# A change to a kernel

A Trainium2 kernel in raw Bass. Each change is traced through the code before it is run; then its result is given, and at the end why.

## The inputs

The reference program's inputs, by name, type and shape:

~~~text
L0_attn_x: float32 [16, 512, 128]
L0_attn_ln_g: float32 [128]
L0_attn_ln_b: float32 [128]
L0_attn_Wq: float32 [128, 128]
L0_attn_bq: float32 [128]
L0_attn_Wk: float32 [128, 128]
L0_attn_bk: float32 [128]
L0_attn_Wv: float32 [128, 128]
L0_attn_bv: float32 [128]
L0_attn_Wp: float32 [128, 128]
L0_attn_Wo: float32 [128, 128]
L0_attn_bo: float32 [128]
L0_attn_u_bias: float32 [16, 8]
L0_attn_v_bias: float32 [16, 8]
L0_ffn_k0: bool [256, 512]
L0_ffn_k1: bool [512, 512]
L0_ffn_k2: bool [512, 128]
L0_ffn_s0: float32 []
L0_ffn_s1: float32 []
L0_ffn_s2: float32 []
~~~

## The kernel

This version passes the check below. Parts that the changes do not touch are left out, as marked.

~~~python
from contextlib import ExitStack
import concourse.bass as bass
from concourse import mybir
ALU = mybir.AluOpType
ACT = mybir.ActivationFunctionType
F32 = mybir.dt.float32
F32R = mybir.dt.float32r
U8 = mybir.dt.uint8
P = 128
EPS = 1e-5
GROUP = 4
ROWS = 26
def attention_mlp(nc, x, consts, stack_w, wp, pe_t, k0, k1, k2, out):
    B, S, D = x.shape
    H, DH = 16, 8
    assert D == P and H * DH == P and S == 512 and k0.shape[1] == S
    NT = S // P
    UNITS = B * H
    GROUPS = H // GROUP
    F1, F2 = k0.shape[1], k1.shape[1]
    C1, C2 = F1 // P, F2 // P
    SCALE = float(DH) ** -0.5
    PITCH = S + 1
    SHIFT_H = 8
    CONTENT_LAG = 6
    TURN_H = 2 * CONTENT_LAG + 5
    VALUES_H = TURN_H + 1
    N_X = 4
    N_POS = 4
    N_SC = 6
    N_SHIFT = 6
    N_PT = 4
    N_ACT = 3
    shift = nc.dram_tensor("shift", [N_SHIFT, S * PITCH], F32, kind="Internal").ap()
    with ExitStack() as ctx:
        def sb(name, shape, dt=F32):
            return ctx.enter_context(nc.sbuf_tensor(name, shape, dt))
        def psum(name, shape):
            return ctx.enter_context(nc.psum_tensor(name, shape, F32))
        def sem(name):
            return ctx.enter_context(nc.semaphore(name))
        c_sb = sb("c_sb", [P, consts.shape[1]])
        at = [0]
        def const(width):
            at[0] += width
            return c_sb[:, at[0] - width:at[0]]
        id_sb = const(P)
        cols = const(8)
        G, BB, BO, S0, S1, S2, LOW_Q, LOW_K = (cols[:, i:i + 1] for i in range(8))
        bv_row = const(D)
        w_sb = {n: const(D) for n in ("v", "o")}
        bias_q = const(GROUPS)
        bk_rows = const(GROUPS * DH).rearrange("p (g d) -> p g d", d=DH)
        uk_rows = const(GROUPS * DH).rearrange("p (g d) -> p g d", d=DH)
        u_all = const(D).rearrange("p (h d) -> p h d", d=DH)
        v_all = const(D).rearrange("p (h d) -> p h d", d=DH)
        assert at[0] == consts.shape[1]
        stack_w_sb = sb("stack_w_sb", [P, 2, GROUPS * P])
        wq, wk = stack_w_sb[:, 0, :], stack_w_sb[:, 1, :]
        bias_k = sb("bias_k", [P, GROUPS])
        biased = sb("biased", [P, H, DH])
        by_bias = sb("by_bias", [P, 2, H])
        bk_uk = sb("bk_uk", [P, GROUPS, DH])
        col2 = sb("col2", [P, 2])
        w0 = sb("w0", [P, F1], F32R)
        w1 = sb("w1", [P, C1, F2], F32R)
        w2 = sb("w2", [P, C2, D], F32R)
# ... lines 68 to 76 left out
        z_t = sb("z_t", [P, S])
        z_q = sb("z_q", [P, S])
        QS = sb("q_stack", [P, GROUPS, S], F32R)
        KS = sb("k_stack", [P, GROUPS, S], F32R)
        PS = sb("p_stack", [P, GROUPS, S], F32R)
        v_sb = sb("v_sb", [P, 2, NT, H, DH + 1])
        pos_sb = sb("pos_sb", [P, N_POS, NT, PITCH])
        sc_sb = sb("sc_sb", [P, N_SC, NT, S])
# ... lines 85 to 90 left out
        wp_sb, pe_sb = o_t, heads[:, :, :, :].rearrange("p t h d -> p (t h d)")
# ... lines 92 to 100 left out
        ps_con = psum("ps_con", [P, 2, S])
        ps_pt = psum("ps_pt", [P, 2, S])
        ps_av = psum("ps_av", [P, 4, P])
        ps_job = psum("ps_job", [P, S])
        s_c = sem("s_c")
        s_w = sem("s_w")
        s_wb = sem("s_wb")
        s_ones = sem("s_ones")
        s_bias = sem("s_bias")
        s_wf = sem("s_wf")
        s_x = [sem(f"s_x{i}") for i in range(N_X)]
        s_chain = sem("s_chain")
        s_pool = sem("s_pool")
        s_bn = sem("s_bn")
        s_st = sem("s_st")
        s_rstd = sem("s_rstd")
        s_zt = sem("s_zt")
        s_x1, s_z = sem("s_x1n"), sem("s_z")
        s_job = sem("s_job")
        s_jev = sem("s_jev")
        s_hl = sem("s_hl")
        s_qs, s_ks, s_ps = sem("s_qs"), sem("s_ks"), sem("s_ps")
        s_pos, s_con = sem("s_pos"), sem("s_con")
# ... lines 124 to 126 left out
        s_ttr = sem("s_ttr")
        s_sub = sem("s_sub")
        s_pt = sem("s_pt")
        s_exp = sem("s_exp")
        s_av = sem("s_av")
        s_oev = sem("s_oev")
        s_out = sem("s_out")
        ONES = 4
        def wait(eng, s, n):
            if n > 0:
                eng.wait_ge(s, n)
        ORDER = []
        AT = {}
        def add(half, name, b, c=0, many=1):
            AT.setdefault(half, []).append((name, b, c, 0, many))
            for i in range(1, many):
                AT.setdefault(half + i, []).append((name, b, c, i, many))
        EARLY = ((-32, "TZ", 0), (-31, "PG", 0), (-30, "QG", 0), (0, "KG", 0), (1, "PG", 1), (1, "T1", 0),
                 (2, "QG", 1), (4, "PG", 2), (4, "L0", 0), (5, "L0", 1), (6, "KG", 1), (7, "PG", 3), (7, "L0", 2),
                 (8, "V", 0), (9, "QG", 2), (10, "KG", 2), (11, "L0", 3))
        FRONT = ((-16, "T1", 0), (-9, "TZ", 0), (-6, "V", 0), (-5, "QG", 0), (-3, "L0", 0), (-1, "KG", 0),
                 (1, "KG", 1), (2, "QG", 1), (3, "L0", 1), (7, "L0", 2), (9, "QG", 2), (10, "KG", 2), (11, "L0", 3))
        MIDDLE = ((12, "L1", 0, 2), (14, "KG", 3), (15, "QG", 3), (17, "L1", 1, 2), (20, "L1", 2, 2),
                  (24, "L1", 3, 2), (36, "L2", 0, 2), (38, "TO", 0), (40, "TO", 1))
        BACK = ((51, "TO", 2), (54, "TO", 3), (60, "TH", 0), (62, "WO", 0), (64, "TY", 0))
        END = ((46, "TO", 2), (51, "TO", 3), (52, "TH", 0), (53, "WO", 0), (54, "TY", 0))
        for b in range(B):
            for half, name, c, *many in (FRONT if b else EARLY) + MIDDLE + (BACK if b < B - 1 else END):
                add(32 * b + half, name, b, c, *many)
        STATS, NORM_X, NORM_Z = -50, -41, -27
        HALVES = range(-32, 2 * UNITS + 32)
        STEPS = range(-16, UNITS + 16)
        for h in HALVES:
            ORDER += [j[:3] for j in AT.get(h, []) if j[3] == j[4] - 1]
        JOB = {j: i + 1 for i, j in enumerate(ORDER)}
        def parts(h):
            return AT.get(h, [])
        def taken(h):
            return [j[:3] for j in AT.get(h, []) if j[3] == j[4] - 1]
        def job(name, b, c=0):
            return JOB[(name, b, c)] if b >= 0 else 0
        BANK = {("TZ", 0, 0): ps_pt[:, 0, :], ("QG", 0, 0): ps_pt[:, 1, :], ("PG", 0, 0): ps_con[:, 0, :],
                ("PG", 0, 1): ps_con[:, 1, :], ("PG", 0, 2): ps_con[:, 0, :], ("PG", 0, 3): ps_con[:, 1, :],
                ("KG", 0, 0): ps_pt[:, 0, :]}
        RAW = {("QG", 0, 0): sc_sb[:, 4, 0, :], ("KG", 0, 0): sc_sb[:, 4, 1, :], ("PG", 0, 0): sc_sb[:, 5, 0, :],
               ("PG", 0, 1): sc_sb[:, 5, 1, :], ("PG", 0, 2): sc_sb[:, 5, 2, :], ("PG", 0, 3): sc_sb[:, 5, 3, :]}
        SPLITS = ("T1", "L0", "L1", "QG", "KG")
        ACTS = {}
        for j in ORDER:
            if j[0] in SPLITS and j not in RAW:
                ACTS[j] = len(ACTS)
        def batch_at(h, half):
            b, rest = divmod(h - half, 32)
            return b if rest == 0 and 2 <= b < B else None
        def unit(n, lag):
            return n - lag if 0 <= n - lag < UNITS else None
        def half_of(h, lag):
            k = h - lag
            return divmod(k, 2) if 0 <= k < 2 * UNITS else (None, None)
        def blocks(h, lag):
            u, i = divmod(h - lag, 2)
            return [(v, t) for v, t in ((u - 1, i + 2), (u, i)) if 0 <= v < UNITS]
        def content_end(u):
            return 2 * u + 3 + 2 * CONTENT_LAG
        def score_halves(h):
            return min(max(h + 1, 0), 2 * UNITS + 2)
        def scored(h, lag):
            k = h - lag
            return 0 if k < 0 else min(k + 1, 2) + 2 * max(min(k, 2 * UNITS - 1) - 1, 0) \
                + min(max(k - 2 * UNITS + 1, 0), 2)
        def scale_rows(eng, b, k):
            src, dst = x_sb[:, b % N_X], (x1_sb, z_sb)[k]
            for t in range(NT):
                last = eng.tensor_scalar(dst[:, t, :], src[:, t, :], mv[:, t, 0:1], rstd[:, k, t:t + 1],
                                         ALU.subtract, ALU.mult)
            last.then_inc((s_x1, s_z)[k], 1)
        def chunks(flat):
            return flat.rearrange("(a q c) -> q a c", a=4, q=P // 4)
        block = ctx.enter_context(nc.Block())
        @block.sync
        def _(sp):
            def load_x(b):
                wait(sp, s_out, 16 * (b - N_X + 1))
                sp.dma_start(x_sb[:, b % N_X].rearrange("p t d -> p (t d)"), chunks(x[b].rearrange("s d -> (s d)"))) \
                  .then_inc(s_x[b % N_X], 16)
            load_x(0)
            sp.dma_start(stack_w_sb[:, :, :].rearrange("p a c -> p (a c)"), stack_w).then_inc(s_w, 16)
            for dst, src in ((k0_u8, k0), (k1_u8, k1), (k2_u8, k2)):
                sp.dma_start(dst, src.rearrange("(a p) n -> p a n", p=P)).then_inc(s_wb, 16)
            load_x(1)
            for n in STEPS:
                it, slot = n // 16, n % 16
                if it >= 2 and slot == 1:
                    sp.wait_ge(s_jev, job("TY", it - 2))
                    sp.dma_start(chunks(out[it - 2].rearrange("s d -> (s d)")),
                                 x_sb[:, (it - 2) % N_X].rearrange("p t d -> p (t d)")).then_inc(s_out, 16)
                if 0 <= it and it + 2 < B and slot == 4:
                    load_x(it + 2)
                u = unit(n, 1)
                if u is not None:
                    sp.wait_ge(s_pe, score_halves(2 * u + 3))
                    if u >= N_SHIFT:
                        v = u - N_SHIFT
                        sp.wait_ge(s_in[v % N_SC], 16 * (v // N_SC + 1))
                    sp.dma_start(chunks(shift[u % N_SHIFT]),
                                 pos_sb[:, u % N_POS].rearrange("p t c -> p (t c)")) \
                      .then_inc(s_out_w[u % N_POS], 16)
            sp.wait_ge(s_jev, job("TY", B - 1))
            sp.dma_start(chunks(out[B - 1].rearrange("s d -> (s d)")),
                         x_sb[:, (B - 1) % N_X].rearrange("p t d -> p (t d)")).then_inc(s_out, 16)
            sp.wait_ge(s_out, 16 * B)
        @block.gpsimd
        def _(pool):
            done = [0]
            def own(ins):
                done[0] += 1
                ins.then_inc(s_pool, 1)
                pool.wait_ge(s_pool, done[0])
            pool.memset(half_pow[:, :], -0.5).then_inc(s_ones, 1)
            pool.memset(pos_sb[:, :, :, 0:1], 0.0).then_inc(s_ones, 1)
            pool.memset(v_sb[:, :, :, :, DH:DH + 1], 1.0).then_inc(s_ones, 1)
            def scales(b):
                pool.wait_ge(s_st, b + 1)
                own(pool.tensor_scalar(var_eps[:, 1, :], mv[:, :, 1], 1.0 + EPS, EPS * EPS, ALU.mult, ALU.add))
                own(pool.tensor_tensor(rstd[:, 1, :], var_eps[:, 1, :], half_pow[:, :], ALU.pow))
                if b < 2:
                    pool.sem_inc(s_rstd, 1)
                own(pool.tensor_scalar(var_eps[:, 0, :], mv[:, :, 1], EPS, None, ALU.add))
                own(pool.tensor_tensor(rstd[:, 0, :], var_eps[:, 0, :], half_pow[:, :], ALU.pow))
                if b < 2:
                    pool.sem_inc(s_rstd, 1)
            def norm(b, k):
                wait(pool, s_job, job(("T1", "TZ")[k], b - 1))
                scale_rows(pool, b, k)
            def stack(dst, src, low, ready):
                own(pool.tensor_tensor(dst, src, low.broadcast_to([P, S]), ALU.mult))
                own(pool.tensor_tensor(dst, src, dst.bitcast(F32), ALU.subtract))
                pool.sem_inc(ready, 1)
            def split(name, b, c):
                k = ACTS[(name, b, c)]
                src = act_sb[:, k % N_ACT, :]
                pool.wait_ge(s_jev, job(name, b, c))
                if name in ("QG", "KG"):
                    dst, low, ready = {"QG": (QS, LOW_Q, s_qs), "KG": (KS, LOW_K, s_ks)}[name]
                    dst = dst[:, c, :]
                    if b == 0 and c == 1 and name == "QG":
                        pool.wait_ge(s_qs, 1)
                    if b > 0:
                        pool.wait_ge(s_con, scored(content_end(H * (b - 1) + GROUP * (c + 1) - 1), 2 * CONTENT_LAG))
                    own(pool.tensor_tensor(dst, src, low.broadcast_to([P, S]), ALU.mult))
                    pool.tensor_tensor(dst, src, dst.bitcast(F32), ALU.subtract).then_inc(s_hl, 1)
                    pool.wait_ge(s_hl, k + 1)
                    pool.sem_inc(ready, 1)
                else:
                    dst, read = {"T1": (x1_t[:, :, :], job("L0", b - 1, C1 - 1)),
                                 "L0": (h1[:, c], job("L1", b - 1, C2 - 1)),
                                 "L1": (h2[:, c], job("L2", b - 1))}[name]
                    wait(pool, s_job, read)
                    own(pool.tensor_copy(dst[:, 0, :], src))
                    pool.tensor_tensor(dst[:, 1, :], src, dst[:, 0, :].bitcast(F32), ALU.subtract) \
                        .then_inc(s_hl, 1)
            scales(0)
            pool.wait_ge(s_c, 16)
            for h in HALVES:
                for name, b, c in taken(h):
                    if (name, b, c) == ("KG", 0, 0):
                        pool.wait_ge(s_jev, job("KG", 0))
                        stack(KS[:, 0, :], RAW[("KG", 0, 0)], LOW_K, s_ks)
                    elif (name, b, c) in ACTS:
                        split(name, b, c)
                if h == 5:
                    scales(1)
                b = batch_at(h, NORM_X)
                if b is not None:
                    scales(b)
                    norm(b, 0)
# ... lines 303 to 306 left out
        def _(act):
            act.wait_ge(s_ones, ONES)
            act.activation(nmax[:, 0, :], half_pow[:, 0:NT], ACT.Identity, bias=0.0, scale=1.0)
            act.dma_start(c_sb[:, :], consts).then_inc(s_c, 16)
            act.dma_start(wp_sb[:, :], wp).then_inc(s_w, 16)
            act.dma_start(pe_sb[:, :], pe_t).then_inc(s_w, 16)
            act.wait_ge(s_c, 16)
            def take_job(name, b, c):
                k = job(name, b, c)
                if name in ("V", "TO", "WO", "TY"):
                    return
                act.wait_ge(s_job, k)
                if (name, b, c) == ("TZ", 0, 0):
                    act.activation(z_q[:, :], BANK[(name, b, c)], ACT.Identity, bias=BB, scale=G).then_inc(s_jev, 1)
                    return
                if (name, b, c) in RAW:
                    if name == "PG":
                        act.copy(RAW[(name, b, c)], BANK[(name, b, c)]).then_inc(s_jev, 1)
                        return
                    if name == "KG":
                        act.wait_ge(s_bias, 3)
                    bias = (bias_q, bias_k)[name == "KG"]
                    act.activation(RAW[(name, b, c)], BANK[(name, b, c)], ACT.Identity, bias=bias[:, c:c + 1],
                                   scale=1.0).then_inc(s_jev, 1)
                    if name == "QG":
                        act.activation(z_t[:, :].rearrange("d (a q t) -> d t q a", a=4, t=NT),
                                       BANK[("TZ", 0, 0)].rearrange("d (t q a) -> d t q a", a=4, t=NT),
                                       ACT.Identity, bias=BB, scale=G).then_inc(s_zt, 1)
                    return
                if name in SPLITS:
                    wait(act, s_hl, ACTS[(name, b, c)] - N_ACT + 1)
                    dst = act_sb[:, ACTS[(name, b, c)] % N_ACT, :]
                if name == "T1":
                    last = act.copy(dst, ps_job[:, :])
                elif name == "TH":
                    last = act.copy(o_t[:, :], ps_job[:, :])
                elif name == "TZ":
                    last = act.activation(z_q[:, :], ps_job[:, :], ACT.Identity, bias=BB, scale=G)
                elif name in ("QG", "KG"):
                    bias = (bias_q, bias_k)[name == "KG"]
                    last = act.activation(dst, ps_job[:, :], ACT.Identity, bias=bias[:, c:c + 1], scale=1.0)
                elif name in ("L0", "L1"):
                    if b == 0:
                        act.wait_ge(s_bias, 4)
                    k = ("L0", "L1").index(name)
                    last = act.activation(dst, ps_job[:, :], ACT.Relu, scale=col2[:, k:k + 1])
                else:
                    wait(act, s_job, job("TY", b - 1))
                    last = act.activation(y_t[:, :], ps_job[:, :], ACT.Identity, bias=BO, scale=S2)
                last.then_inc(s_jev, 1)
            for h in HALVES:
                u, i = half_of(h, SHIFT_H)
# ... lines 359 to 365 left out
                if todo:
# ... lines 367 to 371 left out
                    if len(to) == 2:
                        to = bass.AP(tensor=to[0].tensor, offset=to[0].offset,
                                     ap=[to[0].ap[0], [to[1].offset - to[0].offset, 2], [1, S]])
                        act.copy(to, ps_pos[:, :, :]).then_inc(s_pe, 1)
                    else:
                        act.copy(to[0], ps_pos[:, 0, :]).then_inc(s_pe, 1)
                u, i = half_of(h, TURN_H)
                if u is not None:
# ... lines 380 to 387 left out
                    take_job(*j)
                for name, b, c in taken(h - 1):
                    if name == "TZ" and b > 0:
                        act.wait_ge(s_jev, job("TZ", b))
                        act.copy(z_t[:, :].rearrange("d (a q t) -> d t q a", a=4, t=NT),
                                 z_q[:, :].rearrange("d (t q a) -> d t q a", a=4, t=NT)).then_inc(s_zt, 1)
        @block.vector
        def _(dve):
            done = [0]
            def own(ins):
                done[0] += 1
                ins.then_inc(s_chain, 1)
                dve.wait_ge(s_chain, done[0])
            dve.memset(ps_av[:, :, :], 0.0).then_inc(s_ones, 1)
            def norm_stats(b, part):
                src = x_sb[:, b % N_X]
                if part == 0:
                    dve.wait_ge(s_x[b % N_X], 16 * (b // N_X + 1))
                    wait(dve, s_x1, b)
                    wait(dve, s_z, b)
                for t in range(2 * part, 2 * part + 2) if part < 2 else ():
                    dve.bn_stats(stats[:, t, :], src[:, t, :]).then_inc(s_bn, 1)
                if part == 2:
                    dve.wait_ge(s_bn, NT * (b + 1))
                    for t in range(NT):
                        last = dve.bn_aggr(mv[:, t, :], stats[:, t, :])
                    last.then_inc(s_st, 1)
            def stack(dst, src, low, ready):
                own(dve.tensor_tensor(dst, src, low.broadcast_to([P, S]), ALU.mult))
                dve.tensor_tensor(dst, src, dst.bitcast(F32), ALU.subtract).then_inc(ready, 1)
            def take_job(name, b, c):
                if name not in ("V", "TO", "WO", "TY"):
                    return
                dve.wait_ge(s_job, job(name, b, c))
                if name == "V":
                    wait(dve, s_av, 2 * H * (b - 1))
                    last = dve.tensor_tensor(
                        v_sb[:, b % 2, :, :, 0:DH],
                        ps_job[:, :].rearrange("p (j h d) -> p j h d", j=NT, d=DH),
                        bv_row.rearrange("p (h d) -> p h d", d=DH).unsqueeze(1)
                        .broadcast_to([P, NT, H, DH]), ALU.add)
                elif name == "TO":
                    four = ps_job[:, :].rearrange("p (h t r) -> p h t r", h=GROUP, t=NT)
                    own(dve.reciprocal(r_sum[:, :, :], four[:, :, :, DH]))
                    last = dve.tensor_tensor(heads[:, :, GROUP * c:GROUP * (c + 1), :].rearrange("p t h d -> p h t d"),
                                             four[:, :, :, 0:DH],
                                             r_sum[:, :, :].unsqueeze(3).broadcast_to([P, GROUP, NT, DH]), ALU.mult)
                elif name == "WO":
                    last = dve.tensor_tensor(y_t[:, :], ps_job[:, :], y_t[:, :], ALU.add)
                else:
                    x_out = x_sb[:, b % N_X].rearrange("p t c -> p (t c)")
                    last = dve.tensor_tensor(x_out, ps_job[:, :], x_out, ALU.add)
                last.then_inc(s_jev, 1)
            for k in range(3):
                norm_stats(0, k)
            dve.wait_ge(s_rstd, 1)
            scale_rows(dve, 0, 1)
            dve.wait_ge(s_c, 16)
            dve.wait_ge(s_w, 48)
            def heads_first(w):
                return w.rearrange("p (h r) -> p h r", r=32)
            for i, (w, by) in enumerate(((wp_sb[:, :], v_all), (wk, u_all))):
                own(dve.tensor_tensor(biased[:, :, :], heads_first(w)[:, :, 0:DH], by, ALU.mult))
                own(dve.reduce_sum(by_bias[:, i, :], biased[:, :, :], axis=mybir.AxisListType.X))
                for r in (ROWS - 2, ROWS - 1):
                    last = dve.tensor_copy(heads_first(w)[:, :, r], by_bias[:, i, :])
                last.then_inc(s_bias, 1)
            own(dve.tensor_tensor(bk_uk[:, :, :], bk_rows, uk_rows, ALU.mult))
            dve.reduce_sum(bias_k[:, :], bk_uk[:, :, :], axis=mybir.AxisListType.X).then_inc(s_bias, 1)
            dve.tensor_scalar(col2[:, 0:2], cols[:, 3:5], 2.0, None, ALU.mult).then_inc(s_bias, 1)
            dve.wait_ge(s_wb, 48)
            half0 = y_t[:, :]
            dve.tensor_scalar(w0[:, :], k0_u8[:, 0, :], 2.0, None, ALU.mult)
            own(dve.tensor_scalar(half0, k0_u8[:, 1, :], 2.0, None, ALU.mult))
            dve.tensor_tensor(w0[:, :], w0[:, :].bitcast(F32), half0, ALU.subtract).then_inc(s_wf, 1)
            dve.wait_ge(s_jev, job("PG", 0, 0))
            stack(PS[:, 0, :], RAW[("PG", 0, 0)], LOW_K, s_ps)
            dve.wait_ge(s_jev, job("QG", 0, 0))
            stack(QS[:, 0, :], RAW[("QG", 0, 0)], LOW_Q, s_qs)
            dve.wait_ge(s_rstd, 2)
            scale_rows(dve, 0, 0)
            for h in HALVES:
                for name, b, c in taken(h):
                    if name == "PG" and c > 0:
                        dve.wait_ge(s_jev, job("PG", 0, c))
                        stack(PS[:, c, :], RAW[("PG", 0, c)], LOW_K, s_ps)
                if 2 <= h < 5:
                    norm_stats(1, h - 2)
                if h == 5:
                    dve.tensor_scalar(w1[:, :, :], k1_u8, 2.0, -1.0, ALU.mult, ALU.add).then_inc(s_wf, 1)
                    dve.tensor_scalar(w2[:, :, :], k2_u8, 2.0, -1.0, ALU.mult, ALU.add).then_inc(s_wf, 1)
                if h == 9:
                    dve.wait_ge(s_rstd, 4)
                    dve.wait_ge(s_job, job("T1", 0))
                    scale_rows(dve, 1, 0)
                    scale_rows(dve, 1, 1)
                o, i = half_of(h - 1, VALUES_H)
                if i == 1 and o % 4 == 3:
                    dve.wait_ge(s_av, 2 * (o + 1))
                    k = o // GROUP
                    if k >= 2:
                        dve.wait_ge(s_job, job("TO", (k - 2) // GROUPS, (k - 2) % GROUPS))
                    dve.tensor_copy(o_sb[:, k % 2, :, :], ps_av[:, :, :]).then_inc(s_oev, 1)
                todo = blocks(h, 2 * CONTENT_LAG)
                before = scored(h - 1, 2 * CONTENT_LAG)
# ... lines 493 to 502 left out
                for k, (m, t) in enumerate(todo):
                    dve.wait_ge(s_ttr, before + k + 1)
                    dve.tensor_scalar(sc_sb[:, m % N_SC, t, :], sc_sb[:, m % N_SC, t, :],
                                      nmax[:, m % N_SC, t:t + 1], None, ALU.subtract).then_inc(s_sub, 1)
                    if k == 0:
                        for j in taken(h):
                            take_job(*j)
                for k in range(3):
                    b = batch_at(h, STATS + k)
                    if b is not None:
                        norm_stats(b, k)
        @block.tensor
        def _(pe):
            pe.wait_ge(s_c, 16)
            pe.wait_ge(s_ones, ONES)
            def job_parts(name, b, c):
                out = BANK.get((name, b, c), ps_job[:, :])
                if name == "QG":
                    return [lambda: pe.matmul(out, wq[:, c * P:(c + 1) * P], z_q[:, :],
                                              start=True, stop=True)]
                if name in ("KG", "V"):
                    pe.wait_ge(s_zt, b + 1)
                if name == "KG":
                    return [lambda: pe.matmul(out, wk[:, c * P:(c + 1) * P], z_t[:, :],
                                              start=True, stop=True)]
                if name == "PG":
                    return [lambda: pe.matmul(out, wp_sb[:, c * P:(c + 1) * P], pe_sb[:, :],
                                              start=True, stop=True)]
                if name == "WO":
                    return [lambda: pe.matmul(ps_job[:, :], w_sb["o"], o_t[:, :], start=True, stop=True)]
                if name in ("T1", "TZ", "V", "TO", "TH", "TY"):
                    def block(t):
                        dst, cut = out[:, t * P:(t + 1) * P], slice(t * P, (t + 1) * P)
                        if name == "V":
                            return pe.matmul(dst, z_t[:, cut], w_sb["v"], start=True, stop=True)
                        if name == "TO":
                            if t == 0:
                                pe.wait_ge(s_oev, GROUPS * b + c + 1)
                            return pe.transpose(dst, o_sb[:, (GROUPS * b + c) % 2, t, :], id_sb)
                        if name == "TH":
                            return pe.transpose(dst, heads[:, t, :, :].rearrange("p h d -> p (h d)"), id_sb)
                        if name == "TY":
                            return pe.transpose(dst, y_t[:, cut], id_sb)
                        src, ready = ((x1_sb, s_x1), (z_sb, s_z))[name == "TZ"]
                        if t == 0:
                            pe.wait_ge(ready, b + 1)
                        return pe.transpose(dst, src[:, t, :], id_sb)
                    return [lambda t=t: block(t) for t in range(NT)]
                w, src, before = {"L0": (w0, x1_t[:, :, :].unsqueeze(1), [("T1", b, 0)]),
                                  "L1": (w1, h1, [("L0", b, a) for a in range(C1)]),
                                  "L2": (w2, h2, [("L1", b, a) for a in range(C2)])}[name]
                def product(a, hl):
                    if b == 0 and c == 0 and a == 0 and hl == 0:
                        pe.wait_ge(s_wf, {"L0": 1, "L1": 2, "L2": 3}[name])
                    if hl == 0:
                        pe.wait_ge(s_hl, ACTS[before[a]] + 1)
                    lhs = w[:, c * P:(c + 1) * P] if name == "L0" else w[:, a, c * P:(c + 1) * P]
                    return pe.matmul(ps_job[:, :], lhs, src[:, a, hl, :],
                                     start=(a == 0 and hl == 0), stop=(a == len(before) - 1 and hl == 1))
                return [lambda a=a, hl=hl: product(a, hl) for a in range(len(before)) for hl in range(2)]
            banked = [0]
            def do_job(name, b, c, part, many):
                k, todo = job(name, b, c), job_parts(name, b, c)
                first, end = (-(-len(todo) * i // many) for i in (part, part + 1))
                if part == 0 and (name, b, c) not in BANK:
                    wait(pe, s_jev, banked[0])
                    banked[0] = k
                if part == 0 and (name, b, c) in BANK:
                    if name in ("QG", "PG") and c == 0:
                        pe.wait_ge(s_w, 48)
                    if name == "PG":
                        pe.wait_ge(s_bias, 1)
                        if c >= 2:
                            pe.wait_ge(s_jev, job("PG", 0, c - 2))
                    if name == "QG":
                        pe.wait_ge(s_jev, job("TZ", 0))
                    if name == "KG":
                        pe.wait_ge(s_bias, 2)
                        pe.wait_ge(s_jev, job("TZ", 0))
                for i in range(first, end):
                    last = todo[i]()
                if end == len(todo):
                    last.then_inc(s_job, 1)
            def at(u):
                h = u % H
                base = 32 * (h % GROUP)
                return slice(base, base + ROWS), h // GROUP
            def positions(u, t, bank, last):
                b, (rows, g) = u // H, at(u)
                if t == 0 and u % GROUP == 0:
                    pe.wait_ge(s_qs, GROUPS * b + g + 1)
                    pe.wait_ge(s_ps, g + 1 if b == 0 else GROUPS)
                ins = pe.matmul(ps_pos[:, bank, :], QS[rows, g, t * P:(t + 1) * P], PS[rows, g, :],
                                start=True, stop=True)
                if last:
                    ins.then_inc(s_pos, 1)
            def content(u, t, bank, before):
                b, (rows, g) = u // H, at(u)
                if t == 0 and u % GROUP == 0:
                    pe.wait_ge(s_ks, GROUPS * b + g + 1)
                wait(pe, s_ttr, before)
                pe.matmul(ps_con[:, bank, :], QS[rows, g, t * P:(t + 1) * P], KS[rows, g, :],
                          start=True, stop=True).then_inc(s_con, 1)
            def turn(u, i):
                if i == 0:
                    pe.wait_ge(s_sub, scored(content_end(u) - 1, 2 * CONTENT_LAG) + 1)
                wait(pe, s_exp, 2 * u + i)
                for j in (2 * i, 2 * i + 1):
                    for t in range(NT):
                        last = pe.transpose(ps_pt[:, j % 2, t * P:(t + 1) * P],
                                            sc_sb[:, u % N_SC, t, j * P:(j + 1) * P], id_sb)
                last.then_inc(s_pt, 1)
            def values(u, i):
                b, h = u // H, u % H
                if i == 0:
                    if h == 0:
                        pe.wait_ge(s_jev, job("V", b))
                    if h % 4 == 0:
                        wait(pe, s_oev, u // 4)
                pe.wait_ge(s_exp, 2 * u + i + 1)
                for j in (2 * i, 2 * i + 1):
                    for t in range(NT):
                        last = pe.matmul(ps_av[32 * t:32 * t + DH + 1, h % 4, :], v_sb[:, b % 2, j, h, :],
                                         pt_sb[:, j, t * P:(t + 1) * P], start=(j == 0), stop=(j == NT - 1))
                last.then_inc(s_av, 1)
            for half in HALVES:
                pos, con = blocks(half, 0), blocks(half, 2 * CONTENT_LAG)
                bank = {v: k for k, v in enumerate(sorted(pos, key=lambda v: v[0] % N_POS))}
                if pos:
                    wait(pe, s_pe, score_halves(half - 1))
                for k in range(2):
                    if k < len(pos):
# ... lines 635 to 638 left out
                u, i = half_of(half, TURN_H)
                if u is not None:
                    turn(u, i)
                for j in parts(half):
                    do_job(*j)
                u, i = half_of(half, VALUES_H)
                if u is not None:
                    values(u, i)
def kernel(**inputs):
# ... lines 648 to 650 left out
    D, S, H, DH = 128, 512, 16, 8
    GR = H // GROUP
    def spread(a):
        a = np.asarray(a)
        lead = a.shape[:-1]
        o = np.zeros((*lead, H, 32), a.dtype)
        for piece in range(3):
            o[..., DH * piece:DH * piece + DH] = a.reshape(*lead, H, DH)
        return o.reshape(*lead, H * 32)
# ... lines 660 to 664 left out
    def every(a):
        return np.broadcast_to(np.asarray(a).reshape(1, -1), (D, np.asarray(a).size))
# ... lines 667 to 671 left out
    bias_q = np.where(ones_rows.reshape(-1) > 0, np.float32(1.0), spread(g["attn_bq"].reshape(1, D))[0])
# ... lines 673 to 681 left out
    def by_row(a):
        return np.ascontiguousarray(np.moveaxis(a.reshape(GR, D, -1), 0, 1)).reshape(D, -1)
# ... lines 684 to 697 left out
    for name, a in data.items():
        a = np.ascontiguousarray(a)
        arrays[f"in_{name}"] = a
        args.append(nc.dram_tensor(f"in_{name}", a.shape, mybir.dt.from_np(a.dtype), kind="ExternalInput").ap())
    out = nc.dram_tensor("out", g["attn_x"].shape, F32, kind="ExternalOutput").ap()
# ... lines 703 to 706 left out
~~~

## The check

Each version is built for the chip and then run in the instruction-level simulator with its race detector on. The run must end, and the outputs must be finite and agree with the reference within bounds. A version can fail by a data race, a semaphore race, a deadlock, NaN or inf, wrong values, a read of memory that it has not written, or a refusal by the build. The simulator fills memory that was never written with NaN and refuses most reads of bytes that still belong to an earlier tile.

## Change 1, to the kernel above

~~~diff
--- before.py
+++ after.py
@@ -61,6 +61,7 @@
         biased = sb("biased", [P, H, DH])
         by_bias = sb("by_bias", [P, 2, H])
         bk_uk = sb("bk_uk", [P, GROUPS, DH])
+        low_bias_q = sb("low_bias_q", [P, 1])
         col2 = sb("col2", [P, 2])
         w0 = sb("w0", [P, F1], F32R)
         w1 = sb("w1", [P, C1, F2], F32R)
@@ -103,10 +104,12 @@
         ps_av = psum("ps_av", [P, 4, P])
         ps_job = psum("ps_job", [P, S])
         s_c = sem("s_c")
-        s_w = sem("s_w")
+        s_wq, s_wk = sem("s_wq"), sem("s_wk")
+        s_wp = sem("s_wp")
         s_wb = sem("s_wb")
         s_ones = sem("s_ones")
         s_bias = sem("s_bias")
+        s_low = sem("s_low")
         s_wf = sem("s_wf")
         s_x = [sem(f"s_x{i}") for i in range(N_X)]
         s_chain = sem("s_chain")
@@ -131,7 +134,7 @@
         s_av = sem("s_av")
         s_oev = sem("s_oev")
         s_out = sem("s_out")
-        ONES = 4
+        ONES = 5
         def wait(eng, s, n):
             if n > 0:
                 eng.wait_ge(s, n)
@@ -141,13 +144,14 @@
             AT.setdefault(half, []).append((name, b, c, 0, many))
             for i in range(1, many):
                 AT.setdefault(half + i, []).append((name, b, c, i, many))
-        EARLY = ((-32, "TZ", 0), (-31, "PG", 0), (-30, "QG", 0), (0, "KG", 0), (1, "PG", 1), (1, "T1", 0),
-                 (2, "QG", 1), (4, "PG", 2), (4, "L0", 0), (5, "L0", 1), (6, "KG", 1), (7, "PG", 3), (7, "L0", 2),
-                 (8, "V", 0), (9, "QG", 2), (10, "KG", 2), (11, "L0", 3))
+        EARLY = ((-32, "TZ", 0), (-31, "QG", 0), (-30, "PG", 0), (0, "KG", 0), (1, "T1", 0), (1, "PG", 1),
+                 (2, "QG", 1), (3, "L0", 0), (4, "L0", 1), (4, "PG", 2), (5, "V", 0), (6, "L0", 2), (7, "KG", 1),
+                 (7, "PG", 3), (8, "L0", 3), (9, "QG", 2), (22, "KG", 2))
         FRONT = ((-16, "T1", 0), (-9, "TZ", 0), (-6, "V", 0), (-5, "QG", 0), (-3, "L0", 0), (-1, "KG", 0),
                  (1, "KG", 1), (2, "QG", 1), (3, "L0", 1), (7, "L0", 2), (9, "QG", 2), (10, "KG", 2), (11, "L0", 3))
         MIDDLE = ((12, "L1", 0, 2), (14, "KG", 3), (15, "QG", 3), (17, "L1", 1, 2), (20, "L1", 2, 2),
                   (24, "L1", 3, 2), (36, "L2", 0, 2), (38, "TO", 0), (40, "TO", 1))
+        WARM = {h: 2 for h in range(12)}
         BACK = ((51, "TO", 2), (54, "TO", 3), (60, "TH", 0), (62, "WO", 0), (64, "TY", 0))
         END = ((46, "TO", 2), (51, "TO", 3), (52, "TH", 0), (53, "WO", 0), (54, "TY", 0))
         for b in range(B):
@@ -167,13 +171,17 @@
             return JOB[(name, b, c)] if b >= 0 else 0
         BANK = {("TZ", 0, 0): ps_pt[:, 0, :], ("QG", 0, 0): ps_pt[:, 1, :], ("PG", 0, 0): ps_con[:, 0, :],
                 ("PG", 0, 1): ps_con[:, 1, :], ("PG", 0, 2): ps_con[:, 0, :], ("PG", 0, 3): ps_con[:, 1, :],
-                ("KG", 0, 0): ps_pt[:, 0, :]}
-        RAW = {("QG", 0, 0): sc_sb[:, 4, 0, :], ("KG", 0, 0): sc_sb[:, 4, 1, :], ("PG", 0, 0): sc_sb[:, 5, 0, :],
-               ("PG", 0, 1): sc_sb[:, 5, 1, :], ("PG", 0, 2): sc_sb[:, 5, 2, :], ("PG", 0, 3): sc_sb[:, 5, 3, :]}
+                ("KG", 0, 0): ps_pt[:, 0, :], ("QG", 0, 1): ps_pt[:, 1, :]}
+        EV = {}
+        for j in ORDER:
+            if j not in BANK or j[0] == "TZ":
+                EV[j] = len(EV) + 1
+        def ev(name, b, c=0):
+            return EV[(name, b, c)] if b >= 0 else 0
         SPLITS = ("T1", "L0", "L1", "QG", "KG")
         ACTS = {}
         for j in ORDER:
-            if j[0] in SPLITS and j not in RAW:
+            if j[0] in SPLITS and j not in BANK:
                 ACTS[j] = len(ACTS)
         def batch_at(h, half):
             b, rest = divmod(h - half, 32)
@@ -210,14 +218,16 @@
                 sp.dma_start(x_sb[:, b % N_X].rearrange("p t d -> p (t d)"), chunks(x[b].rearrange("s d -> (s d)"))) \
                   .then_inc(s_x[b % N_X], 16)
             load_x(0)
-            sp.dma_start(stack_w_sb[:, :, :].rearrange("p a c -> p (a c)"), stack_w).then_inc(s_w, 16)
+            sp.dma_start(wp_sb[:, :], wp).then_inc(s_wp, 16)
+            sp.dma_start(wq, stack_w[:, 0:GROUPS * P]).then_inc(s_wq, 16)
+            sp.dma_start(wk, stack_w[:, GROUPS * P:2 * GROUPS * P]).then_inc(s_wk, 16)
             for dst, src in ((k0_u8, k0), (k1_u8, k1), (k2_u8, k2)):
                 sp.dma_start(dst, src.rearrange("(a p) n -> p a n", p=P)).then_inc(s_wb, 16)
             load_x(1)
             for n in STEPS:
                 it, slot = n // 16, n % 16
                 if it >= 2 and slot == 1:
-                    sp.wait_ge(s_jev, job("TY", it - 2))
+                    sp.wait_ge(s_jev, ev("TY", it - 2))
                     sp.dma_start(chunks(out[it - 2].rearrange("s d -> (s d)")),
                                  x_sb[:, (it - 2) % N_X].rearrange("p t d -> p (t d)")).then_inc(s_out, 16)
                 if 0 <= it and it + 2 < B and slot == 4:
@@ -231,7 +241,7 @@
                     sp.dma_start(chunks(shift[u % N_SHIFT]),
                                  pos_sb[:, u % N_POS].rearrange("p t c -> p (t c)")) \
                       .then_inc(s_out_w[u % N_POS], 16)
-            sp.wait_ge(s_jev, job("TY", B - 1))
+            sp.wait_ge(s_jev, ev("TY", B - 1))
             sp.dma_start(chunks(out[B - 1].rearrange("s d -> (s d)")),
                          x_sb[:, (B - 1) % N_X].rearrange("p t d -> p (t d)")).then_inc(s_out, 16)
             sp.wait_ge(s_out, 16 * B)
@@ -258,19 +268,15 @@
             def norm(b, k):
                 wait(pool, s_job, job(("T1", "TZ")[k], b - 1))
                 scale_rows(pool, b, k)
-            def stack(dst, src, low, ready):
-                own(pool.tensor_tensor(dst, src, low.broadcast_to([P, S]), ALU.mult))
-                own(pool.tensor_tensor(dst, src, dst.bitcast(F32), ALU.subtract))
-                pool.sem_inc(ready, 1)
             def split(name, b, c):
                 k = ACTS[(name, b, c)]
                 src = act_sb[:, k % N_ACT, :]
-                pool.wait_ge(s_jev, job(name, b, c))
+                pool.wait_ge(s_jev, ev(name, b, c))
                 if name in ("QG", "KG"):
                     dst, low, ready = {"QG": (QS, LOW_Q, s_qs), "KG": (KS, LOW_K, s_ks)}[name]
                     dst = dst[:, c, :]
-                    if b == 0 and c == 1 and name == "QG":
-                        pool.wait_ge(s_qs, 1)
+                    if b == 0 and (name, c) in (("QG", 2), ("KG", 1)):
+                        pool.wait_ge(ready, c)
                     if b > 0:
                         pool.wait_ge(s_con, scored(content_end(H * (b - 1) + GROUP * (c + 1) - 1), 2 * CONTENT_LAG))
                     own(pool.tensor_tensor(dst, src, low.broadcast_to([P, S]), ALU.mult))
@@ -289,10 +295,7 @@
             pool.wait_ge(s_c, 16)
             for h in HALVES:
                 for name, b, c in taken(h):
-                    if (name, b, c) == ("KG", 0, 0):
-                        pool.wait_ge(s_jev, job("KG", 0))
-                        stack(KS[:, 0, :], RAW[("KG", 0, 0)], LOW_K, s_ks)
-                    elif (name, b, c) in ACTS:
+                    if (name, b, c) in ACTS:
                         split(name, b, c)
                 if h == 5:
                     scales(1)
@@ -308,30 +311,28 @@
             act.wait_ge(s_ones, ONES)
             act.activation(nmax[:, 0, :], half_pow[:, 0:NT], ACT.Identity, bias=0.0, scale=1.0)
             act.dma_start(c_sb[:, :], consts).then_inc(s_c, 16)
-            act.dma_start(wp_sb[:, :], wp).then_inc(s_w, 16)
-            act.dma_start(pe_sb[:, :], pe_t).then_inc(s_w, 16)
+            act.dma_start(pe_sb[:, :], pe_t).then_inc(s_wp, 16)
             act.wait_ge(s_c, 16)
             def take_job(name, b, c):
                 k = job(name, b, c)
                 if name in ("V", "TO", "WO", "TY"):
                     return
+                if (name, b, c) in BANK and c > 0 or (name, b) == ("KG", 0) and c == 0:
+                    return
                 act.wait_ge(s_job, k)
                 if (name, b, c) == ("TZ", 0, 0):
                     act.activation(z_q[:, :], BANK[(name, b, c)], ACT.Identity, bias=BB, scale=G).then_inc(s_jev, 1)
                     return
-                if (name, b, c) in RAW:
-                    if name == "PG":
-                        act.copy(RAW[(name, b, c)], BANK[(name, b, c)]).then_inc(s_jev, 1)
-                        return
-                    if name == "KG":
-                        act.wait_ge(s_bias, 3)
-                    bias = (bias_q, bias_k)[name == "KG"]
-                    act.activation(RAW[(name, b, c)], BANK[(name, b, c)], ACT.Identity, bias=bias[:, c:c + 1],
-                                   scale=1.0).then_inc(s_jev, 1)
-                    if name == "QG":
-                        act.activation(z_t[:, :].rearrange("d (a q t) -> d t q a", a=4, t=NT),
-                                       BANK[("TZ", 0, 0)].rearrange("d (t q a) -> d t q a", a=4, t=NT),
-                                       ACT.Identity, bias=BB, scale=G).then_inc(s_zt, 1)
+                if (name, b, c) == ("QG", 0, 0):
+                    act.wait_ge(s_bias, 1)
+                    act.activation(QS[:, 0, :], BANK[(name, b, c)], ACT.Identity, bias=low_bias_q[:, 0:1],
+                                   scale=LOW_Q).then_inc(s_low, 1)
+                    return
+                if (name, b, c) == ("PG", 0, 0):
+                    act.activation(PS[:, 0, :], BANK[(name, b, c)], ACT.Identity, scale=LOW_K).then_inc(s_low, 1)
+                    act.activation(z_t[:, :].rearrange("d (a q t) -> d t q a", a=4, t=NT),
+                                   BANK[("TZ", 0, 0)].rearrange("d (t q a) -> d t q a", a=4, t=NT),
+                                   ACT.Identity, bias=BB, scale=G).then_inc(s_zt, 1)
                     return
                 if name in SPLITS:
                     wait(act, s_hl, ACTS[(name, b, c)] - N_ACT + 1)
@@ -343,11 +344,13 @@
                 elif name == "TZ":
                     last = act.activation(z_q[:, :], ps_job[:, :], ACT.Identity, bias=BB, scale=G)
                 elif name in ("QG", "KG"):
+                    if b == 0 and name == "KG":
+                        act.wait_ge(s_bias, 4)
                     bias = (bias_q, bias_k)[name == "KG"]
                     last = act.activation(dst, ps_job[:, :], ACT.Identity, bias=bias[:, c:c + 1], scale=1.0)
                 elif name in ("L0", "L1"):
                     if b == 0:
-                        act.wait_ge(s_bias, 4)
+                        act.wait_ge(s_bias, 5)
                     k = ("L0", "L1").index(name)
                     last = act.activation(dst, ps_job[:, :], ACT.Relu, scale=col2[:, k:k + 1])
                 else:
@@ -388,7 +391,7 @@
                     take_job(*j)
                 for name, b, c in taken(h - 1):
                     if name == "TZ" and b > 0:
-                        act.wait_ge(s_jev, job("TZ", b))
+                        act.wait_ge(s_jev, ev("TZ", b))
                         act.copy(z_t[:, :].rearrange("d (a q t) -> d t q a", a=4, t=NT),
                                  z_q[:, :].rearrange("d (t q a) -> d t q a", a=4, t=NT)).then_inc(s_zt, 1)
         @block.vector
@@ -398,6 +401,7 @@
                 done[0] += 1
                 ins.then_inc(s_chain, 1)
                 dve.wait_ge(s_chain, done[0])
+            dve.memset(KS[:, GROUPS - 1, :].bitcast(F32), 0.0).then_inc(s_ones, 1)
             dve.memset(ps_av[:, :, :], 0.0).then_inc(s_ones, 1)
             def norm_stats(b, part):
                 src = x_sb[:, b % N_X]
@@ -412,9 +416,13 @@
                     for t in range(NT):
                         last = dve.bn_aggr(mv[:, t, :], stats[:, t, :])
                     last.then_inc(s_st, 1)
-            def stack(dst, src, low, ready):
-                own(dve.tensor_tensor(dst, src, low.broadcast_to([P, S]), ALU.mult))
-                dve.tensor_tensor(dst, src, dst.bitcast(F32), ALU.subtract).then_inc(ready, 1)
+            def stack(dst, src, bias, low, ready):
+                if bias is None:
+                    own(dve.tensor_tensor(dst, src, low.broadcast_to([P, S]), ALU.mult))
+                    dve.tensor_tensor(dst, src, dst.bitcast(F32), ALU.subtract).then_inc(ready, 1)
+                else:
+                    own(dve.tensor_scalar(dst, src, bias, low, ALU.add, ALU.mult))
+                    dve.scalar_tensor_tensor(dst, src, bias, dst.bitcast(F32), ALU.add, ALU.subtract).then_inc(ready, 1)
             def take_job(name, b, c):
                 if name not in ("V", "TO", "WO", "TY"):
                     return
@@ -443,10 +451,11 @@
             dve.wait_ge(s_rstd, 1)
             scale_rows(dve, 0, 1)
             dve.wait_ge(s_c, 16)
-            dve.wait_ge(s_w, 48)
+            dve.tensor_tensor(low_bias_q[:, :], bias_q[:, 0:1], LOW_Q, ALU.mult).then_inc(s_bias, 1)
             def heads_first(w):
                 return w.rearrange("p (h r) -> p h r", r=32)
-            for i, (w, by) in enumerate(((wp_sb[:, :], v_all), (wk, u_all))):
+            for i, (w, by, landed, n) in enumerate(((wp_sb[:, :], v_all, s_wp, 32), (wk, u_all, s_wk, 16))):
+                dve.wait_ge(landed, n)
                 own(dve.tensor_tensor(biased[:, :, :], heads_first(w)[:, :, 0:DH], by, ALU.mult))
                 own(dve.reduce_sum(by_bias[:, i, :], biased[:, :, :], axis=mybir.AxisListType.X))
                 for r in (ROWS - 2, ROWS - 1):
@@ -455,22 +464,27 @@
             own(dve.tensor_tensor(bk_uk[:, :, :], bk_rows, uk_rows, ALU.mult))
             dve.reduce_sum(bias_k[:, :], bk_uk[:, :, :], axis=mybir.AxisListType.X).then_inc(s_bias, 1)
             dve.tensor_scalar(col2[:, 0:2], cols[:, 3:5], 2.0, None, ALU.mult).then_inc(s_bias, 1)
+            dve.wait_ge(s_low, 1)
+            dve.scalar_tensor_tensor(QS[:, 0, :], BANK[("QG", 0, 0)], bias_q[:, 0:1], QS[:, 0, :].bitcast(F32),
+                                     ALU.add, ALU.subtract).then_inc(s_qs, 1)
+            dve.wait_ge(s_low, 2)
+            dve.tensor_tensor(PS[:, 0, :], BANK[("PG", 0, 0)], PS[:, 0, :].bitcast(F32), ALU.subtract).then_inc(s_ps, 1)
+            dve.wait_ge(s_rstd, 2)
+            scale_rows(dve, 0, 0)
             dve.wait_ge(s_wb, 48)
             half0 = y_t[:, :]
             dve.tensor_scalar(w0[:, :], k0_u8[:, 0, :], 2.0, None, ALU.mult)
             own(dve.tensor_scalar(half0, k0_u8[:, 1, :], 2.0, None, ALU.mult))
             dve.tensor_tensor(w0[:, :], w0[:, :].bitcast(F32), half0, ALU.subtract).then_inc(s_wf, 1)
-            dve.wait_ge(s_jev, job("PG", 0, 0))
-            stack(PS[:, 0, :], RAW[("PG", 0, 0)], LOW_K, s_ps)
-            dve.wait_ge(s_jev, job("QG", 0, 0))
-            stack(QS[:, 0, :], RAW[("QG", 0, 0)], LOW_Q, s_qs)
-            dve.wait_ge(s_rstd, 2)
-            scale_rows(dve, 0, 0)
             for h in HALVES:
                 for name, b, c in taken(h):
-                    if name == "PG" and c > 0:
-                        dve.wait_ge(s_jev, job("PG", 0, c))
-                        stack(PS[:, c, :], RAW[("PG", 0, c)], LOW_K, s_ps)
+                    if (name, b, c) in BANK and (c > 0 or name == "KG"):
+                        dve.wait_ge(s_job, job(name, b, c))
+                        dst, bias, low, ready = {"PG": (PS, None, LOW_K, s_ps), "QG": (QS, bias_q, LOW_Q, s_qs),
+                                                 "KG": (KS, bias_k, LOW_K, s_ks)}[name]
+                        if name == "KG":
+                            dve.wait_ge(s_bias, 4)
+                        stack(dst[:, c, :], BANK[(name, b, c)], bias if bias is None else bias[:, c:c + 1], low, ready)
                 if 2 <= h < 5:
                     norm_stats(1, h - 2)
                 if h == 5:
@@ -513,8 +527,13 @@
                         norm_stats(b, k)
         @block.tensor
         def _(pe):
+            pe.wait_ge(s_ones, ONES)
+            def warm(n):
+                for i in range(n):
+                    pe.matmul(ps_av[:, :, :].rearrange("p h c -> p (h c)"), KS[:, GROUPS - 1, 0:P],
+                              KS[:, GROUPS - 1, :], start=True, stop=True)
+            warm(16)
             pe.wait_ge(s_c, 16)
-            pe.wait_ge(s_ones, ONES)
             def job_parts(name, b, c):
                 out = BANK.get((name, b, c), ps_job[:, :])
                 if name == "QG":
@@ -566,19 +585,22 @@
                 first, end = (-(-len(todo) * i // many) for i in (part, part + 1))
                 if part == 0 and (name, b, c) not in BANK:
                     wait(pe, s_jev, banked[0])
-                    banked[0] = k
+                    banked[0] = ev(name, b, c)
                 if part == 0 and (name, b, c) in BANK:
-                    if name in ("QG", "PG") and c == 0:
-                        pe.wait_ge(s_w, 48)
-                    if name == "PG":
-                        pe.wait_ge(s_bias, 1)
-                        if c >= 2:
-                            pe.wait_ge(s_jev, job("PG", 0, c - 2))
-                    if name == "QG":
-                        pe.wait_ge(s_jev, job("TZ", 0))
+                    if name == "PG" and c == 0:
+                        warm(2)
+                        pe.wait_ge(s_wp, 32)
+                        pe.wait_ge(s_bias, 2)
+                    if name == "PG" and c >= 2:
+                        pe.wait_ge(s_ps, c - 1)
+                    if name == "QG" and c == 0:
+                        warm(3)
+                        pe.wait_ge(s_wq, 16)
+                        pe.wait_ge(s_jev, ev("TZ", 0))
+                    if name == "QG" and c == 1:
+                        pe.wait_ge(s_qs, 1)
                     if name == "KG":
-                        pe.wait_ge(s_bias, 2)
-                        pe.wait_ge(s_jev, job("TZ", 0))
+                        pe.wait_ge(s_bias, 3)
                 for i in range(first, end):
                     last = todo[i]()
                 if end == len(todo):
@@ -598,6 +620,8 @@
                     ins.then_inc(s_pos, 1)
             def content(u, t, bank, before):
                 b, (rows, g) = u // H, at(u)
+                if t == 0 and u == 0:
+                    pe.wait_ge(s_ps, GROUPS)
                 if t == 0 and u % GROUP == 0:
                     pe.wait_ge(s_ks, GROUPS * b + g + 1)
                 wait(pe, s_ttr, before)
@@ -616,7 +640,7 @@
                 b, h = u // H, u % H
                 if i == 0:
                     if h == 0:
-                        pe.wait_ge(s_jev, job("V", b))
+                        pe.wait_ge(s_jev, ev("V", b))
                     if h % 4 == 0:
                         wait(pe, s_oev, u // 4)
                 pe.wait_ge(s_exp, 2 * u + i + 1)
@@ -641,6 +665,9 @@
                     turn(u, i)
                 for j in parts(half):
                     do_job(*j)
+                if half == -30:
+                    warm(6)
+                warm(WARM.get(half, 0))
                 u, i = half_of(half, VALUES_H)
                 if u is not None:
                     values(u, i)
~~~

### Trace

1. The diff, in order.
   - New `low_bias_q` [P,1].
   - `s_w` becomes `s_wq`, `s_wk`, `s_wp`; new `s_low`; `ONES` 4 to 5.
   - `EARLY` is reordered: QG 0 before PG 0, V at half 5, KG 1 at 7, KG 2 moved from half 10 to 22. New `WARM`.
   - `BANK` gains QG(0,1) in `ps_pt[:, 1]`; `RAW` goes; `EV`/`ev` number `s_jev`; `ACTS` excludes `BANK`.
   - sync: `wp` load moves here, `stack_w` is split in two. pool: `stack` goes, new waits in `split`. act: writes QS/PS group 0 directly.
   - vector: zeroes KS group 3, takes the banked splits. tensor: `warm` matmuls into `ps_av`, new waits for banked jobs, `content` waits for `s_ps`.

2. `s_ones`: pool gives 3, the vector engine 2 (KS group 3 and `ps_av`), total 5 = `ONES`. The warm matmuls read `KS[:, GROUPS - 1]`, zeroed, and write `ps_av`, whose memset is also counted. `ps_av` is 4·128 fp32 = 2 KiB, one bank. The warm result is zero on all partitions, so the rows that `values` leaves alone stay zero. The last warm is at half 11, and values begin at half 18. KG(0,3), which overwrites KS group 3, is issued at half 14, and its pool split waits for `s_jev` behind that job; the Trainium skill's page on TensorE says matmuls complete in program order, so warm reads have ended by then.

3. Weight loads. `s_wp` gets 16 from `wp` and 16 from `pe_t`; both waiters ask 32. `s_wq` and `s_wk` have one DMA each and are awaited at 16. `s_bias` on the vector engine: `low_bias_q` 1, wp 2, wk 3, `bias_k` 4, `col2` 5. Waits are 1 for QG 0, 2 for PG, 3 for KG, 4 for `bias_k`, 5 for L0/L1. Every renumbered count matches its producer.

4. Does the group-0 path collide in PSUM? TZ is in `ps_pt` bank 0, QG 0 in `ps_pt` bank 1, PG 0 in `ps_con` bank 0. act reads QG then raises `s_low` to 1; the vector engine reads bank 1 only after that. act reads PG, raises 2, then reads TZ's bank while the vector engine reads `ps_con` bank 0. QG(0,1) waits `s_qs` ≥ 1 before reusing bank 1. KG(0,0) waits `s_zt` ≥ 1 before reusing bank 0. PG 2 waits `s_ps` ≥ 1, PG 3 ≥ 2. `content` at half 12 waits `s_ps` ≥ 4, by which time both `ps_con` banks are read. Turn at half 17 follows the `s_ks` ≥ 1 and `s_qs` ≥ 2 waits already made by PE at halves 12 and 8. Those accesses are ordered.

5. Operands: the fused vector instructions take one PSUM tensor, with [P,1] fp32 scalars and at most one SBUF tensor. That keeps to the skill's PSUM limit of one PSUM tensor input. Each uses an allowed engine for its memory.

6. `s_jev`. `EV` keeps TZ(0,0) as 1 and T1(0) as 2. PE waited for 1 before QG 0, and each later non-banked job waits `banked[0]`, the previous `ev`. Banked jobs no longer increment it: act returns for them or uses `s_low`. The count stays serial across act and the vector engine. `s_qs`: vector 1 and 2, then pool's QG 2 waits ≥ 2. `s_ks`: vector 1, then pool's KG 1 waits ≥ 1. Increments are ordered.

7. Do the values of `s_ks` still name the groups? In the old schedule KG came as 0 at half 0, 1 at 6, 2 at 10, 3 at 14. `MIDDLE` still has `(14, "KG", 3)`, but `EARLY` now has `(22, "KG", 2)`. Batch 0's order is KG 0 (0), KG 1 (7), KG 3 (14), KG 2 (22). Pool runs `taken(h)` in that order and ends each split with `pool.sem_inc(ready, 1)`. So `s_ks` reads 1 after KS 0, 2 after KS 1, 3 after KS 3, 4 after KS 2.

8. The reader is `pe.wait_ge(s_ks, GROUPS * b + g + 1)` in `content`. For u = 4, g = 1, it asks 2: KS 1 is written. For u = 8, g = 2, it asks 3, which KG 3's increment meets, while KS group 2 is written only on the way to 4. For u = 12, g = 3, it asks 4: fine. At half 28, `blocks(28, 12)` gives (7, 2) and (8, 0), so PE reads `KS[rows, 2, :]` there.

9. Does another wait order pool's two writes of `KS[:, 2, :]` before half 28? PE issues the KG 2 projection at half 22, but its completion only starts act's copy and then pool's split. Before L1(0,3), PE waits for KG 2's `s_jev`, which act raises before pool works. L1's own `s_hl` waits name L0 splits only.

10. The slot reuse in act is the indirect candidate: `wait(act, s_hl, ACTS[...] - N_ACT + 1)`. With KG 2 at index k, its completion makes `s_hl` k + 1. L1(0,3), finished at half 25, is k + 1 and waits for k − 1. QG(1,0) at half 27 is k + 2 and waits for k. Only L0(1,0), index k + 3 at half 29, waits for k + 1, and that is after the content of half 28. TZ(1) at 23 and V(1) at 26 use no split. Positions at u = 12 wait `s_qs` ≥ 4, met by pool's QG 3 at half 15, before KG 2. The printed `s_ttr`, `s_sub` and `s_exp` waits carry no completion of pool's KG 2 split. Lines 493 to 502, 635 to 638 and act's lines are left out, but the printed `content` wait is the one meant to guard KS.

11. Is this a semaphore race instead? The third and fourth increments both come from pool in a fixed order, so the value 3 always means KS 3. The wait is deterministic but guards the wrong group. What remains is a write and a read of `KS[:, 2, :]` with nothing between them. With six halves between, the data may often land in time, so wrong values are less sure than the unordered pair.

12. Deadlock: PE's early waits `s_jev` 1, `s_bias` 2 and 3, `s_qs` 1 and `s_ps` all have producers that run without waiting for later PE work; V at half 5 needs only `s_zt` from act. No cycle appears.

13. Ranking: the unordered pool write and PE read of KS group 2 at u = 8 holds on every schedule and is the first fault found. The forecast is a data race.

Verdict before the run: it fails with a data race (chance of passing: 5 in 100).

### Result

The version failed with a data race.

~~~text
RaceCondition: Single-core race (core 0)
READ(k_stack) without proper synchronization with prior op WRITE(k_stack) which is Pool instruction #44, but this READ is only synchronized with Pool instructions through #40.
Prior Instruction I-975 :  PL TensorTensor wait:S[s_pool]>=22 out=[dt.float32r@k_stack_set+1024:[[2048, 128], [1, 512]]] in=[dt.float32@act_sb_set+512:[[1536, 128], [1, 512]], dt.float32@k_stack_set+1024:[[2048, 128], [1, 512]]] op=AluOpType.subtract  update:S[s_hl]++1
Current Instruction I-13022 :  PE Matmult wait:S[s_ttr]>=30 out=[dt.float32@ps_con_set+512:[[1024, 128], [1, 512]]] in=[dt.float32r@k_stack_set+1024:[[2048, 26], [1, 512]], dt.float32r@q_stack_set+1024:[[2048, 26], [1, 128]]] start_tensor_calc=True stop_tensor_calc=True tile_size=(32, 128) tile_position=(0, 0)  update:S[s_con]++1
~~~

## Trying a fix

Steps 7 and 8 found it: Pool #44 writes `k_stack_set+1024`, KS group 2, and I-13022 reads it synchronized only through #40; #44 is not covered, because 3 names KG 3. Putting KG 2 before half 14 restores every `g + 1` count; QG and PG already run in order.

~~~diff
--- before.py
+++ after.py
@@ -147,5 +147,5 @@
         EARLY = ((-32, "TZ", 0), (-31, "QG", 0), (-30, "PG", 0), (0, "KG", 0), (1, "T1", 0), (1, "PG", 1),
                  (2, "QG", 1), (3, "L0", 0), (4, "L0", 1), (4, "PG", 2), (5, "V", 0), (6, "L0", 2), (7, "KG", 1),
-                 (7, "PG", 3), (8, "L0", 3), (9, "QG", 2), (22, "KG", 2))
+                 (7, "PG", 3), (8, "L0", 3), (9, "QG", 2), (10, "KG", 2))
         FRONT = ((-16, "T1", 0), (-9, "TZ", 0), (-6, "V", 0), (-5, "QG", 0), (-3, "L0", 0), (-1, "KG", 0),
                  (1, "KG", 1), (2, "QG", 1), (3, "L0", 1), (7, "L0", 2), (9, "QG", 2), (10, "KG", 2), (11, "L0", 3))
~~~

KG now completes as 0, 1, 2, 3, so `s_ks` ≥ 3 covers both writes of `KS[:, 2, :]`. KG 2 becomes split index 7 and asks `s_hl` ≥ 5, which KG 1's split at index 4 supplies without later PE work, so no deadlock appears. `JOB`, `EV` and `ACTS` recompute themselves. The remaining risk is a fault in the new warm matmuls or banked group path that the race hid, or one in a left-out line; it seems small. Chance of passing: 91 in 100.

The patched version passed the check.

The run confirms that with KG 2 at half 10 the check finds neither this race nor a second fault; the patched version was not run on a chip. The patch cures the fault: value 3 of `s_ks` again follows the writes of KS group 2. It gives up only the later place of KG 2, at half 22; the other reordered jobs, the warm matmuls and the banked path stay. Another mend would keep half 22: let `content` ask for `s_ks` ≥ 4 at u = 8, since the fourth increment is then KG 2's (not run).

## Why change 1 failed

The rule comes from the code: `s_ks` only counts, and `content` takes its value as the number of KS groups finished in order 0, 1, 2, 3. Before the change, KG ran at halves 0, 6, 10 and 14, which kept that order. The fault is not only the simulator's: the Trainium skill's architecture page calls unsynchronised concurrent access a real hazard, though six halves of lead may often hide it (not run).

The trace in hindsight. The trace's forecast was right. Steps 7 and 8 decided it, and they hold.

Step 6 is false in "Banked jobs no longer increment it": TZ(0,0) is in `BANK`, and act still gives `s_jev` its increment, which is the value 1 that the same step counts. The step is also too wide in "each later non-banked job waits `banked[0]`": at T1(0), the first such job, `banked[0]` is still 0, so `wait` adds nothing, and nothing was in `ps_job` before it. Neither point touches the finding.

Step 10's indirect path recounts correctly: KG 2 has index 13 and slot 1, and the later waits are 12, 13 and 14. Its concession about left-out lines is settled by the message: none of them ordered the pair. Steps 4 and 12 on banks and deadlock: the patched version keeps the lines they argue from, apart from KG 2's place, and passed. Step 12 is false in "V at half 5 needs only `s_zt` from act": V is not in `BANK`, so `wait(pe, s_jev, banked[0])` also makes it wait for act's copy of L0(0,1). That copy waits for no later PE work, so the conclusion that there is no cycle is not changed by it.

To carry over. When a schedule table moves jobs that increment one counting semaphore, list the new completion order and check that each threshold still means the buffer its reader uses. Jobs in neighbouring tables, such as `MIDDLE` here, belong in that list.
